# A change to a kernel

A Trainium2 kernel in raw Bass. Each change is traced through the code before it is run; then its result is given, and at the end why.

## The inputs

From the reference program:

~~~python
kernel_name = 'mk_adaln_d2_jaxref_r8_57b593'
~~~

The reference program's inputs, by name, type and shape:

~~~text
L0_attn_hidden_states: float32 [4, 256, 256]
L0_attn_W_qkvz: float32 [256, 12288]
L0_attn_W_ba: float32 [256, 64]
L0_attn_conv_w: float32 [8192, 4]
L0_attn_dt_bias: float32 [32]
L0_attn_A_log: float32 [32]
L0_attn_norm_weight: float32 [128]
L0_attn_W_out: float32 [4096, 256]
L0_ffn_wq_gate: int32 [704, 256]
L0_ffn_s_gate: float32 [704]
L0_ffn_wq_up: int32 [704, 256]
L0_ffn_s_up: float32 [704]
L0_ffn_wq_down: int32 [256, 704]
L0_ffn_s_down: float32 [256]
L0_c: float32 [4, 256]
L0_wmod: float32 [256, 1536]
L1_attn_wq: float32 [256, 256]
L1_attn_wk: float32 [256, 256]
L1_attn_wv: float32 [256, 256]
L1_attn_wo: float32 [256, 256]
L1_ffn_factors: float32 [8, 256, 256]
L1_ffn_bias: float32 [256]
L1_c: float32 [4, 256]
L1_wmod: float32 [256, 1536]
~~~

## The kernel

This version passes the check below. Parts that the changes do not touch are left out, as marked.

~~~python
import concourse.bass as bass
from concourse import mybir
from contextlib import ExitStack
import numpy as np
F32 = mybir.dt.float32
BF16 = mybir.dt.bfloat16
F32R = mybir.dt.float32r
I32 = mybir.dt.int32
ALU = mybir.AluOpType
ACT = mybir.ActivationFunctionType
AX = mybir.AxisListType
B, T, D = 4, 256, 256
P = 128
NC = T // P
NT = B * NC
KC = D // P
NKH, R = 16, 2
NVH = NKH * R
DK = 128
CW = 2 * DK + 2 * R * DK
TAPS = 4
BLK = 32
NBLK = P // BLK
HALF = P // 2
SLOTS = NC * NBLK * B * R
# ... lines 26 to 30 left out
MODS = 6
RING = 2 * B + 1
def build(nc, x_d, wqkvz_d, wba_d, convw_d, dtb_d, alog_d, nw_d, wout_d, wg_d, sg_d, wu_d, su_d, wd_d, sd_d,
# ... lines 34 to 36 left out
    def sem(name):
        if name not in sems:
            sems[name] = outer.enter_context(nc.semaphore(name))
        return sems[name]
    def wait(eng, name, value):
        if isinstance(value, int) and value <= 0:
            return
        eng.wait_ge(sem(name), value)
# ... lines 45 to 51 left out
    with outer:
        def sb(name, shape, dt=F32, ctx=outer):
            return ctx.enter_context(nc.sbuf_tensor(name, shape, dt))
        bank = [outer.enter_context(nc.psum_tensor(f"bank{i}", [P, 512], F32)) for i in range(8)]
        gate_dr = nc.dram_tensor("gate_scratch", [4, B, D], F32, kind="Internal").ap()
        alpha_dr = nc.dram_tensor("alpha_scratch", [NVH, B * T], F32, kind="Internal").ap()
        blkin_dr = nc.dram_tensor("blk_in_scratch", [NBLK, B, NC, R, BLK, BLK], F32, kind="Internal").ap()
        tinv_dr, ttin_dr = (nc.dram_tensor(name, [NBLK, B, NC, R, BLK, BLK], F32, kind="Internal").ap()
# ... lines 60 to 74 left out
        def ln_stats(dve, i, b):
            for t in range(NC * b, NC * (b + 1)):
                nc.vector.bn_stats(stats[:, t, :], x[:, t, :]).then_inc(sem("ln_stats"), 1)
            for t in range(NC * b, NC * (b + 1)):
                dve.wait_ge(sem("ln_stats"), i * NT + t + 1)
                nc.vector.bn_aggr(mv[:, t, :], stats[:, t, :]).then_inc(sem("ln_mv"), 1)
        def ln_norm(dve, i, b):
            dve.wait_ge(sem("ln_rstd"), 2 * (i * B + b + 1))
            for t in range(NC * b, NC * (b + 1)):
                nc.vector.tensor_scalar(xn[:, t, :], x[:, t, :], mv[:, t, 0:1], rstd[:, t:t + 1],
                                        ALU.subtract, ALU.mult).then_inc(sem("ln_norm"), 1)
# ... lines 86 to 92 left out
        def ln_power(pool, i, b):
            ts = slice(NC * b, NC * (b + 1))
            pool.wait_ge(sem("ln_mv"), i * NT + NC * (b + 1))
# ... lines 96 to 101 left out
        def ln_turn(pe, i, b, banks=(0, 1)):
            pe.wait_ge(sem("ln_norm"), i * NT + NC * (b + 1))
# ... lines 104 to 122 left out
        beta = sb("beta", [P, NT, NVH])
        def ba(which):
            return bank[7][:].rearrange("p (n x r) -> p n x r", x=2, r=R)[:, :, which, :]
        with ExitStack() as early:
            rvz = sb("rvz", [P, KC, 2 * R * DK], ctx=early)
            wvz0 = [sb(f"wvz_{half}0", [P, KC, 2 * R * DK], F32R, ctx=early) for half in ("hi", "lo")]
            sqk = [sb(f"sqk{i}", [P, 2, T], ctx=early) for i in range(2)]
            cqk = sb("cqk", [P, 2, T], ctx=early)
            rqk = sb("rqk", [P, KC, 2 * DK], ctx=early)
            wqk = [[sb(f"wqk_{half}{p}", [P, KC, 2 * DK], F32R, ctx=early) for half in ("hi", "lo")] for p in range(2)]
# ... lines 133 to 138 left out
        def part(area, lo, shape, dt=F32):
# ... lines 140 to 142 left out
            a = area[:, lo:lo + n]
# ... lines 144 to 148 left out
        wT, dT = [part(area_a, i * 1536, [KC, HT * P]) for i in range(2)], part(area_a, 2 * 1536, [HT, D])
        wraw, draw = [part(area_b, i * 1536, [HT, D], I32) for i in range(2)], part(area_b, 2 * 1536, [KC, HID], I32)
        wnat, dnat = [part(area_b, i * 1536, [HT, D]) for i in range(2)], part(area_b, 2 * 1536, [KC, HID])
        gsil = part(area_b, 2 * 1536, [2, T])
        wn1, wT1, hT2 = (part(area_c, i * 2048, shape) for i, shape in enumerate(([4, KC, D], [4, KC, D], [KC, B * T])))
        gates = part(area_d, 0, [2, 2, B, D])
        def rows(m):
            return P if m < HT - 1 else HREM
        def residual(ch, t_out, b, branch, layer, m, mark):
            g = gates[:, layer, m, b, :].unsqueeze(1).broadcast_to([P, NC, D])
            nc.vector.wait_ge(sem(f"gate_in{layer}"), 32)
            wait(nc.vector, mark, b)
            ch.after(nc.vector.tensor_tensor(t_out, branch, g, ALU.mult))
            xv = x[:, NC * b:NC * (b + 1), :]
            nc.vector.tensor_tensor(xv, xv, t_out, ALU.add).then_inc(sem(mark), 1)
        acc = xn
        with ExitStack() as s1:
            wvz = [wvz0, [sb(f"wvz_{half}1", [P, KC, 2 * R * DK], F32R, ctx=s1) for half in ("hi", "lo")]]
# ... lines 167 to 173 stand in the diff
            sqq = sb("sqq", [P, T], ctx=s1)
            diag = sb("diag", [P, P], ctx=s1)
# ... lines 176 to 179 left out
            ro = [sb(f"ro{i}", [P, 4], ctx=s1) for i in range(2)]
            rcn = [sb(f"rcn{i}", [P, 2], ctx=s1) for i in range(2)]
            cj = [sb(f"cj{i}", [P, NC, R], ctx=s1) for i in range(2)]
# ... lines 183 to 185 left out
            BP1 = sb("BP1", [P, RING - B, 6 * R, P], ctx=s1)
            def bp_of(kh, b):
# ... lines 188 to 196 stand in the diff
            A2 = sb("A2", [P, 2 * NC * R, HALF], ctx=s1)
            zs = hT[:].rearrange("p k n -> p (k n)").rearrange("p (b c n) -> p b c n", b=B, c=NC)
# ... lines 199 to 206 left out
            rt = sb("rt2", [P, NC, D], ctx=s1)
# ... lines 208 to 215 left out
            gx, gn, gu, gw, gl, gd = (Vs[:].rearrange("p b c h d -> p (b c h d)")[:, i * NT * NVH:(i + 1) * NT * NVH]
                                      .rearrange("p (t h) -> p t h", t=NT) for i in range(6))
            alpT = DT[SLOTS:SLOTS + NVH].rearrange("s j i -> s (j i)")
            gcol = modT[:].rearrange("p l n b -> p (l n b)").rearrange("p (g r) -> p g r", g=4)[:, :, 2 * KC * B:3 * KC * B]
            gabs = sb("gabs", [P, 4, KC * B], ctx=s1)
# ... lines 221 to 227 stand in the diff
            NG = NKH * B
            def shift(kh, b, n):
                dk, bb = divmod(b + n, B)
                return kh + dk, bb
            def exists(kh, b, n):
                return not isinstance(kh, int) or 0 <= B * kh + b + n < NG
            PARTS = ((0, hh), (1, hh), (0, hl))
            def pe_qk(kh, p, b, t):
                if t == 0:
                    if b == 0:
                        wait(nc.tensor, "wqk_split", kh + 1)
                    wait(nc.tensor, "conv_qk", at(kh, b, 6))
                for k in range(KC):
                    for n, (w, h) in enumerate(PARTS):
                        last = nc.tensor.matmul(bQK[:, t * T:(t + 1) * T], wqk[p][w][:, k, t * DK:(t + 1) * DK],
# ... lines 243 to 251 left out
            def pe_gram1(kh, p, b):
# ... lines 253 to 258 left out
                last.then_inc(sem("gram"), 1)
# ... lines 260 to 331 left out
            def pe_solve(kh, p, b, n):
                half = bX[:, n % 2 * 256:n % 2 * 256 + 256]
# ... lines 334 to 472 left out
            def merges(b):
                return b == 0
            def late_z(kh, p, b):
                return beside(kh, p, b, LEAD_VZ - 1) if not merges((b - 1) % B) else None
            def pe_step(kh, p, b):
                qk, gram, vz, vt, last = (beside(kh, p, b, n) for n in (LEAD_QK, LEAD_GRAM, LEAD_VZ, LEAD_VZ - 1, -1))
# ... lines 479 to 550 left out
            def act_silu_qk(kh, p, b):
                wait(nc.scalar, "conv_qk", at(kh, b, 6, 6))
                wait(nc.scalar, "gram", at(kh, b, 1, -1))
# ... lines 554 to 556 left out
                wait(nc.scalar, "gram", at(kh, b, 1))
# ... lines 558 to 566 left out
            def act_vs(kh, p, b):
                wait(nc.scalar, "vt", at(kh, b, 1, 1))
                wait(nc.scalar, "vpow", kh + 1)
# ... lines 570 to 572 left out
            def act_y(kh, p, b, c):
# ... lines 574 to 577 left out
                nc.scalar.activation(Y[:, c], bX[:, n % 2 * 256:n % 2 * 256 + 256].rearrange("p (h d) -> p h d", h=R),
                                     ACT.Copy).then_inc(sem("y"), 1)
            def act_merge_diag(kh):
                wait(nc.scalar, "u_mm", kh * U_MM + 1)
                nc.scalar.activation(A1[:].rearrange("p s n -> p (s n)"), bU[:], ACT.Copy, scale=-1.0).then_inc(sem("u_evac"), 1)
            def act_merge_32(kh):
                wait(nc.scalar, "u_mm", kh * U_MM + 2)
                for dst, r in ((U[32:64, :, :, 0:32], slice(32, 64)), (UT[64:96, :, :, 96:128], slice(64, 96)), (UT[0:32, :, :, 32:64], slice(0, 32))):
                    nc.scalar.activation(dst, bU[r, :].rearrange("p (b m n) -> p b m n", b=B, m=NC * R), ACT.Copy).then_inc(sem("u_evac"), 1)
            def act_merge_low(kh, g):
                wait(nc.scalar, "u_mm", kh * U_MM + 3 + g)
                nc.scalar.activation(A2[64:128].rearrange("p s n -> p (s n)"), bU[64:128, :], ACT.Copy, scale=-1.0).then_inc(sem("u_evac"), 1)
            def act_merge_high(kh, g):
                wait(nc.scalar, "u_mm", kh * U_MM + 4 + g)
                nc.scalar.activation(UT[0:64, 2 * g:2 * g + 2, :, 64:128], bU[0:64, :].rearrange("p (b m n) -> p b m n", b=2, m=NC * R),
                                     ACT.Copy).then_inc(sem("u_evac"), 1)
            def act_ss(kh, p, b):
                wait(nc.scalar, "ro", at(kh, b, 1, -1))
                for c in range(NC):
                    wait(nc.scalar, "og", at(kh, b, 2, c + 1))
                    for h in range(R):
                        n = c * R + h
                        wait(nc.scalar, "ss", at(kh, b, 4, n))
                        nc.scalar.activation(junk[:], og[:, c, h, :], ACT.Square, accum_out=ss[b % 2][:, n:n + 1]).then_inc(sem("ss"), 1)
            def act_ogn(kh, p, b):
                wait(nc.scalar, "ro", at(kh, b, 1, 1))
                wait(nc.scalar, "ot", at(kh, b, 1))
                for c in range(NC):
                    for h in range(R):
                        n = c * R + h
                        nc.scalar.activation(ogn[:, c, h, :], og[:, c, h, 0:DK], ACT.Copy, scale=ro[b % 2][:, n:n + 1]).then_inc(sem("ogn"), 1)
            def act_split_qk(kh, p):
                wait(nc.scalar, f"qk_in{p}", (kh - p) * 16 + 32)
                wait(nc.scalar, "qk_mm", at(kh - 1, 0, 1))
                nc.scalar.activation(wqk[p][0][:], rqk[:], ACT.Copy).then_inc(sem("wqk_high"), 1)
            def act_split_vz(kh, p):
                wait(nc.scalar, f"vz_in{p}", (kh - p) * 16 + 32)
# ... lines 615 to 624 stand in the diff
                wait(nc.scalar, "nw_scaled", 1)
                nc.scalar.activation(OTs[:].rearrange("p h c t -> p (h c t)"), bOT[:], ACT.Copy, scale=nw[:, 0:1]).then_inc(sem("ots"), 1)
            def act_turned_up(j, i, pair):
                wait(nc.scalar, "prep_mm", j + 1)
                n = P + rows(2 * pair + 1)
                nc.scalar.activation(wT[i][:, :, 2 * pair * P:2 * pair * P + n], bank[j % 3][:].rearrange("p (k r) -> p k r", k=KC)[:, :, 0:n],
                                     ACT.Copy).then_inc(sem("prep"), 1)
            def act_turned_down(j, pair):
                wait(nc.scalar, "prep_mm", j + 1)
                for m in (2 * pair, 2 * pair + 1):
                    last = nc.scalar.activation(dT[0:rows(m), m, :], bank[j % 3][0:rows(m), m % 2 * T:m % 2 * T + D], ACT.Copy)
                last.then_inc(sem("prep"), 1)
            def act_turned_w1(j, i):
                wait(nc.scalar, "prep_mm", j + 1)
                nc.scalar.activation(wT1[:, i].rearrange("p k d -> p (k d)"), bank[j % 3][:], ACT.Copy,
                                     scale=-HS if i == 0 else 1.0).then_inc(sem("prep"), 1)
            def act_gate(b, m):
                n, r = HT * b + m, rows(m)
# ... lines 643 to 645 left out
            def act_before_ots(kh, b):
                if kh < NKH - 1:
# ... lines 648 to 651 left out
                elif b == 1:
                    for j in range(3, 6):
                        act_turned_up(j, 1, j - 3)
                elif b == 2:
# ... lines 656 to 658 left out
                else:
                    for j in range(9, 12):
                        act_turned_w1(j, j - 9)
# ... lines 662 to 669 stand in the diff
                    if last:
                        act_ogn(*last)
                    act_merge_diag(kh)
# ... lines 673 to 689 left out
                    if vz:
                        act_silu_z(*vz)
# ... lines 692 to 700 stand in the diff
                        act_vs(*vt)
                    act_ogn(*last)
# ... lines 703 to 709 left out
                    if kh + 1 < NKH and b >= 2:
                        act_turn(kh + 1, b - 2)
                    if qk:
# ... lines 713 to 718 stand in the diff
            def dve_tap(kh, p, b, name, bk, dst, first, s):
                for t in range(2):
# ... lines 721 to 725 left out
                    nc.vector.scalar_tensor_tensor(d, bk[:, t * T:(t + 1) * T - s], cw[p][:, first + t, TAPS - 1 - s:TAPS - s], d,
                                                   ALU.mult, ALU.add).then_inc(sem("conv_" + name), 1)
            def dve_scan(kh, p, b, n):
                if kh == 0:
                    wait(nc.vector, "alb_act", b + 1)
                elif b == 0 and n == 0:
# ... lines 732 to 734 left out
                if n < R:
                    nc.vector.tensor_tensor_scan(E1[i][:, h, :], alb[p][:, h, b * T:(b + 1) * T], eye[:], 0.0,
                                                 ALU.mult, ALU.add).then_inc(sem("scan"), 1)
                else:
                    nc.vector.tensor_tensor_scan(E2[i][:, h, :], alb[p][:, h, b * T + P:(b + 1) * T], ident, 0.0,
                                                 ALU.mult, ALU.add).then_inc(sem("scan"), 1)
            def dve_split_qk(kh, p):
                wait(nc.vector, "wqk_high", kh + 1)
                nc.vector.tensor_tensor(wqk[p][1][:], rqk[:], wqk[p][0][:].bitcast(F32), ALU.subtract).then_inc(sem("wqk_split"), 1)
# ... lines 744 to 757 stand in the diff
                wait(nc.vector, "vpow", kh - 1)
                for c, bk in enumerate((bG1, bG2)):
                    wait(nc.vector, "nrm_k", at(kh, b, 2, c))
                    if c == 1:
                        wait(nc.vector, "gram", at(kh, b, 1, 1))
                    nc.vector.tensor_tensor_reduce(diag[:], bk[:, 0:P], ident, 1.0, 1e-6, ALU.mult, ALU.add,
                                                   nrm[p][:, b, 2 + c:3 + c]).then_inc(sem("nrm_k"), 1)
# ... lines 765 to 772 stand in the diff
                nc.vector.tensor_scalar(nrm[p][:, b, 0:2], bG2[:, 256:258], 1e-6, None, ALU.add).then_inc(sem("nrm_q"), 1)
            def dve_bp(kh, p, b, c):
                i = b % 2
                if c == 0:
                    wait(nc.vector, "cj", at(kh, b, 1, 1))
                    wait(nc.vector, "scan", at(kh, b, 4, 4))
                for h in range(R):
                    if c == 0:
                        dst = bp_of(kh, b).rearrange("p (z n) t -> p z (n t)", z=3)[:, 0:3:2, 2 * h * P:2 * (h + 1) * P]
                        g, e = bG1[:].rearrange("p (x t) -> p x t", x=2), E1[i][:, h, :].unsqueeze(1).broadcast_to([P, 2, T])
                    else:
                        dst = bp_of(kh, b)[:, 2 * R + 2 * h:2 * R + 2 * (h + 1), :]
                        g, e = bG2[:, 0:2 * P].rearrange("p (x t) -> p x t", x=2), E2[i][:, h, :].unsqueeze(1).broadcast_to([P, 2, P])
                    nc.vector.scalar_tensor_tensor(dst, g, cj[i][:, c, h:h + 1], e, ALU.mult, ALU.mult).then_inc(sem("bp"), 1)
            def dve_r2(kh, p, b):
                wait(nc.vector, "x_mm", at(kh, b, 3, 2))
                nc.vector.tensor_tensor(R2[:], Vs[:, b, 1], bX[:, 256:512].rearrange("p (h d) -> p h d", h=R), ALU.subtract).then_inc(sem("r2"), 1)
            def dve_og(kh, p, b):
                for c in range(NC):
# ... lines 792 to 795 left out
                    nc.vector.scalar_tensor_tensor(og[:, c, :, 0:DK], bO[:, c * 256:(c + 1) * 256].rearrange("p (h d) -> p h d", h=R),
                                                   vsc[p][:, b, c:c + 1], zs[:, b, c, :].rearrange("p (h d) -> p h d", h=R), ALU.mult, ALU.mult).then_inc(sem("og"), 1)
# ... lines 798 to 802 left out
            def dve_step(kh, p, b):
                qk, gram, vz, last = (beside(kh, p, b, n) for n in (LEAD_QK, LEAD_GRAM, LEAD_VZ, -1))
# ... lines 805 to 810 left out
                def scans(g, lo, hi):
                    for n in range(lo, hi):
                        dve_scan(*g, n)
                ahead = [beside(kh, p, b, LEAD_GRAM + n) for n in range(3)]
# ... lines 815 to 822 stand in the diff
                    dve_scales(*gram)
                    dve_bp(*gram, 0)
                    dve_nrm_q(*gram)
# ... lines 826 to 848 stand in the diff
                    w, q, sc = wnat[i][0:rows(m), m, :], wraw[i][0:rows(m), m, :], wsc[0:rows(m), i, m:m + 1]
                else:
                    w, q, sc = dnat[:, m, :], draw[:, m, :], wsc[:, 2, m:m + 1]
                nc.vector.tensor_scalar(w, q, -128.0, sc, ALU.add, ALU.mult).then_inc(sem("deq"), 1)
            def dve_hact(b, m):
                n, r = HT * b + m, rows(m)
                wait(nc.vector, "up_mm", n + 1)
                wait(nc.vector, "gsil", n + 1)
                nc.vector.tensor_tensor(hact[b][0:r, m, :], gsil[0:r, n % 2, :], bank[2 + n % 2][0:r, 0:T], ALU.mult).then_inc(sem("hact"), 1)
            def dve_behind(kh, b, ch):
                if kh == NKH - 2 and b >= 2:
                    for m in range(HT):
                        dve_dequant(b - 2, m)
                if kh < NKH - 1:
# ... lines 863 to 868 left out
                if b >= 1:
                    nc.vector.wait_ge(sem(f"x_in{b - 1}"), 32)
                    nc.vector.wait_ge(sem("acc"), at(NKH - 1, b, 1))
# ... lines 872 to 874 left out
            def pool_vpow(kh, p):
# ... lines 876 to 878 left out
                nc.gpsimd.tensor_tensor(vsc[p][:], nrm[p][:], npow[:].unsqueeze(1).broadcast_to([P, B, 4]), ALU.pow).then_inc(sem("vpow"), 1)
            def pool_ro(kh, p, b):
# ... lines 881 to 915 stand in the diff
                wait(nc.sync, "conv_qk", at(kh - 1, 0, 6))
                nc.sync.dma_start(rqk[:], wqkvz_d[:, kh * CW:kh * CW + 2 * DK].rearrange("(k p) n -> p k n", p=P)).then_inc(sem(f"qk_in{p}"), 16)
                nc.sync.dma_start(cw[p][:, 0:2, :], convw_d[0:2 * NKH * P].rearrange("(x g p) s -> p x g s", x=2, p=P)[:, :, kh, :])\
                    .then_inc(sem(f"qk_in{p}"), 16)
            def sp_load_alb(kh):
                p = kh % 2
                if kh == 1:
                    wait(nc.sync, "ln_norm", NT)
                    wait(nc.sync, "alpha_out", 16)
                wait(nc.sync, "scan", at(kh - 1, 0, 4))
                nc.sync.dma_start(alb[p].rearrange("p r t -> p (r t)"),
                                  alpha_dr[kh * R:(kh + 1) * R, :].rearrange("(o r) t -> o (r t)", o=1).broadcast_to([P, R * B * T]))\
                    .then_inc(sem(f"alb_in{p}"), 16)
            def sp_load_vz(kh):
# ... lines 930 to 933 left out
                nc.sync.dma_start(cw[p][:, 2:4, :], convw_d.rearrange("(g p) s -> p g s", p=P)[:, 2 * NKH + kh * R:2 * NKH + (kh + 1) * R, :])\
# ... lines 935 to 938 left out
            def sp_blocks_in(kh, b):
                wait(nc.sync, "bp", at(kh, b, 4, 4))
                wait(nc.sync, "blk_in", kh * 16)
                for n in range(NBLK):
                    r = slice(n * BLK, (n + 1) * BLK)
                    nc.sync.dma_start(blkin_dr[n, b].rearrange("c h j i -> j (c h) i"),
                                      bp_of(kh, b)[r, 0:4 * R:2, r]).then_inc(sem(f"blk_dr{b}"), 16)
# ... lines 946 to 957 stand in the diff
                for g in range(2):
                    nc.sync.dma_start(dr[2 * g:2 * g + 2].rearrange("n b c h j i -> (n b c h) (j i)"),
                                      src[g * SLOTS // 2:(g + 1) * SLOTS // 2].rearrange("s j i -> s (j i)")).then_inc(sem(f"t_out{i}"), 16)
            def sp_blocks_read(kh):
                wait(nc.sync, "y", at(kh, 0, 2))
                wait(nc.sync, "t_out0", (kh + 1) * 32)
                for n in range(NBLK - 1):
                    r = slice(n * BLK, (n + 1) * BLK)
                    nc.sync.dma_start(U[r, :, :, n % 2 * BLK:(n % 2 + 1) * BLK].rearrange("p b m i -> p (b m) i"),
                                      tinv_dr[n].rearrange("b c h j i -> j (b c h) i")).then_inc(sem("t_in0"), 16)
                wait(nc.sync, "t_out1", (kh + 1) * 32)
                for n in range(NBLK):
                    r = slice(n * BLK, (n + 1) * BLK)
                    nc.sync.dma_start(UT[r, :, :, r].rearrange("p b m i -> p (b m) i"),
                                      ttin_dr[n].rearrange("b c h j i -> j (b c h) i")).then_inc(sem("t_in1"), 16)
            block = s1.enter_context(nc.Block())
            @block.sync
            def _(sp):
# ... lines 976 to 978 left out
                sp.dma_start(wmod[:, 0, :, 0:2 * D], wmod_src[0][:, :, 0:2 * D]).then_inc(sem("wmod_in0"), 16)
# ... lines 980 to 987 left out
                sp.dma_start(dtb, dtb_d.rearrange("(o h) -> o h", o=1).broadcast_to([P, NVH])).then_inc(sem("wba_in"), 16)
                sp.dma_start(alog, alog_d.rearrange("(o h) -> o h", o=1).broadcast_to([P, NVH])).then_inc(sem("wba_in"), 16)
                sp.dma_start(nw[:], nw_d.rearrange("(p o) -> p o", o=1)).then_inc(sem("nw_in"), 16)
                sp_load_vz(0)
                for k in range(KC):
                    sp.dma_start(wmod[:, 0, k, 2 * D:MODS * D], wmod_src[0][:, k, 2 * D:MODS * D]).then_inc(sem("wmod_in1"), 16)
# ... lines 994 to 1014 left out
                def load_ffn():
                    sp.wait_ge(sem("qk_mm"), NG)
                    sp.wait_ge(sem("wqk_split"), NKH)
# ... lines 1018 to 1058 left out
                for n in range(4):
                    sp.dma_start(gates[:, n // 2, n % 2].rearrange("p b d -> p (b d)"),
                                 gate_dr[n:n + 1].rearrange("o b d -> o (b d)").broadcast_to([P, B * D])).then_inc(sem(f"gate_in{n // 2}"), 16)
                sp.wait_ge(sem("o"), at(NKH - 1, 0, 2))
# ... lines 1063 to 1190 left out
            def _(act):
                act.wait_ge(sem("c_tr"), 1)
                nc.scalar.activation(csil[:].rearrange("p l k b -> p (l k b)"), bank[2][:, 0:2 * KC * B], ACT.Silu).then_inc(sem("csil"), 1)
                half = KC * B
                def place_mod(l, m, bk=bF):
                    src = bk[:, (l * MODS + m) * half:(l * MODS + m + 1) * half]
                    nc.scalar.activation(modT[:, l, m * KC:(m + 1) * KC, :].rearrange("p k b -> p (k b)"), src,
                                         ACT.Copy, bias=float(m in (1, 4))).then_inc(sem("modT"), 1)
# ... lines 1199 to 1202 left out
                def place_alpha(b):
                    act.wait_ge(sem("alb_mm"), b + 1)
                    nc.scalar.activation(alb[0][:, :, b * T:(b + 1) * T], bank[5 + b % 2][:].rearrange("p (r n) -> p r n", r=R),
                                         ACT.Copy).then_inc(sem("alb_act"), 1)
# ... lines 1207 to 1215 left out
                for b in range(B):
                    ln_place(act, 0, b, 0, 0, 1, (5, 6))
                    act.wait_ge(sem("ln_hT"), KC * (b + 1))
                    nc.scalar.activation(hh[:, :, b * T:(b + 1) * T], hT[:, :, b * T:(b + 1) * T], ACT.Copy).then_inc(sem("hh"), 1)
# ... lines 1220 to 1228 left out
                nc.scalar.activation(beta[:].rearrange("p t (h r) -> p (t h) r", r=R), ba(0), ACT.Sigmoid).then_inc(sem("beta"), 1)
# ... lines 1230 to 1234 left out
                for h in range(2):
                    act.wait_ge(sem("alpha_tr"), h + 1)
                    nc.scalar.activation(alpT[:, h * 512:(h + 1) * 512], bank[4 - h][0:NVH, :], ACT.Copy).then_inc(sem("alpha_t"), 1)
# ... lines 1238 to 1286 left out
            def _(dve):
# ... lines 1288 to 1290 left out
                for b in range(B):
                    dve.wait_ge(sem("hh"), b + 1)
                    bs = slice(b * T, (b + 1) * T)
                    nc.vector.tensor_tensor(hl[:, :, bs], hT[:, :, bs], hh[:, :, bs].bitcast(F32), ALU.subtract).then_inc(sem("hl"), 1)
# ... lines 1295 to 1297 left out
                gc.after(nc.vector.tensor_tensor(gx.rearrange("p t (h r) -> p t h r", r=R), ba(1).rearrange("p (t h) r -> p t h r", t=NT),
                                                 dtb.rearrange("p (h r) -> p h r", r=R).unsqueeze(1).broadcast_to([P, NT, NKH, R]), ALU.add))
                nc.vector.scalar_tensor_tensor(gn, gx, -1.0, gx, ALU.mult, ALU.min).then_inc(sem("g_neg"), 1)
# ... lines 1301 to 1306 left out
                gc.after(nc.vector.scalar_tensor_tensor(gl, gl, 1e-30, gd, ALU.add, ALU.mult))
                gc.after(nc.vector.tensor_tensor(gl, gl, gu, ALU.mult))
                gc.after(nc.vector.scalar_tensor_tensor(gl, gx, 0.0, gl, ALU.max, ALU.add))
                nc.vector.scalar_tensor_tensor(gu, gl, -1.0, ea.unsqueeze(1).broadcast_to([P, NT, NVH]), ALU.mult, ALU.mult)\
# ... lines 1311 to 1317 left out
                def lead_bp(g):
                    kh, b = divmod(g, B)
                    dve_scales(kh, kh, b)
                    dve_bp(kh, kh, b, 0)
                    dve_nrm_q(kh, kh, b)
# ... lines 1323 to 1329 stand in the diff
                lead_scans(0)
                dve.wait_ge(sem("const1"), 1)
                for g in range(1, B):
                    lead_taps(g)
                    lead_bp(g - 1)
                    lead_scans(g)
# ... lines 1336 to 1343 stand in the diff
                    if b:
                        lead_bp(g - 1)
                    if g < LEAD_GRAM:
# ... lines 1347 to 1350 left out
                dve_split_vz(1, 1)
                ch = Chain(dve, "gate_chain")
                dve.wait_ge(sem("modT"), 2 * MODS)
                ch.after(nc.vector.scalar_tensor_tensor(gabs[:], gcol, -1.0, gcol, ALU.mult, ALU.max))
                ch.after(nc.vector.tensor_scalar(gabs[:], gabs[:], 0.25, None, ALU.max))
                ch.after(nc.vector.tensor_scalar(gpos[:], gcol, 0.0, 2.0, ALU.is_ge, ALU.mult))
                nc.vector.scalar_tensor_tensor(gcol, gpos[:], -1.0, gabs[:], ALU.add, ALU.mult).then_inc(sem("gates"), 1)
# ... lines 1358 to 1360 left out
                for kh in range(1, NKH):
# ... lines 1362 to 1392 left out
            def _(pool):
                nc.gpsimd.memset(eye[:], 0.0).then_inc(sem("const"), 1)
                nc.gpsimd.memset(mhalf[:], -0.5).then_inc(sem("const"), 1)
                pool.wait_ge(sem("const"), 2)
# ... lines 1397 to 1408 stand in the diff
                pool.wait_ge(sem("ln_tr"), B)
                nc.gpsimd.memset(acc[:].rearrange("p t d -> p (t d)"), 0.0).then_inc(sem("acc0"), 1)
                def split_low(name, p, r, w):
                    nc.gpsimd.tensor_tensor(w[p][1][:], r[:], w[p][0][:].bitcast(F32), ALU.subtract).then_inc(sem(f"{name}_split"), 1)
                pool.wait_ge(sem("wvz_high"), 1)
# ... lines 1414 to 1423 stand in the diff
                        if kh == NKH - 1 and b:
                            ln_power(pool, 1, b - 1)
# ... lines 1426 to 1430 left out
                for i, first in enumerate((0, HD)):
                    for sign, base in ((1, -first), (-1, first + HD - 1)):
                        nc.gpsimd.affine_select(out=split[:, i], in_=split[:, i], compare_op=ALU.is_ge, fill=0.0, base=base,
                                                pattern=[[-32 * sign, 4]], channel_multiplier=sign).then_inc(sem("split"), 1)
# ... lines 1435 to 1437 left out
                for lo in (0, 2 * P):
                    nc.gpsimd.affine_select(out=amask[:, lo:lo + P], in_=amask[:, lo:lo + P], compare_op=ALU.is_ge, fill=1e30, base=0,
                                            pattern=[[-1, P]], channel_multiplier=1).then_inc(sem("amask"), 1)
                for b in range(B - 1):
                    ln_power(pool, 2, b)
        with ExitStack() as s3:
# ... lines 1444 to 1482 left out
            def _(sp):
                sp.dma_start(fac.rearrange("p r (k e) -> p r k e", k=KC), fac_d.rearrange("r (k p) e -> p r k e", p=P)).then_inc(sem("fac_in"), 16)
                sp.dma_start(biasb[:], bias_d.rearrange("(o e) -> o e", o=1).broadcast_to([P, D])).then_inc(sem("fac_in"), 16)
# ... lines 1486 to 1490 left out
            def _(pool):
# ... lines 1492 to 1496 left out
                def spread_sums(q):
# ... lines 1498 to 1500 left out
                    nc.gpsimd.tensor_copy(rsum[:, m].rearrange("p c (h e) -> p c h e", e=HD),
                                          rcp[:, m].unsqueeze(3).broadcast_to([P, NC, 2 * GR, HD])).then_inc(sem("rsum"), 1)
                def power_and_bias(b):
                    ln_power(pool, 3, b)
                    pool.wait_ge(sem("ln_norm"), 3 * NT + NC * (b + 1))
                    pool.wait_ge(sem("mix_rows"), 2)
                    xv = x[:, NC * b:NC * (b + 1), :]
                    nc.gpsimd.tensor_tensor(xv, xv, gbias[:, b, :].unsqueeze(1).broadcast_to([P, NC, D]), ALU.add).then_inc(sem("biased"), 1)
# ... lines 1509 to 1519 left out
                nc.gpsimd.tensor_scalar(gscale[:], gates[:, 1, 1], float(RANK) ** -0.5, None, ALU.mult).then_inc(sem("mix_rows"), 1)
                nc.gpsimd.tensor_tensor(gbias[:], gates[:, 1, 1], biasb[:].unsqueeze(1).broadcast_to([P, B, D]), ALU.mult).then_inc(sem("mix_rows"), 1)
# ... lines 1522 to 1527 left out
            def _(dve):
# ... lines 1529 to 1547 left out
                def piece_copies(g, j):
# ... lines 1549 to 1552 left out
                    src, cols = bank[j][:, 3 * P:4 * P], slice(b * T + c * P, b * T + (c + 1) * P)
# ... lines 1554 to 1568 left out
                def divided(q):
# ... lines 1570 to 1574 left out
                    nc.vector.tensor_tensor(atT[:, m, :], bank[6 + m][:, 0:T], rTs[:], ALU.mult).then_inc(sem("attn"), 1)
# ... lines 1576 to 1614 left out
            def _(act):
                for m in range(KC):
                    act.wait_ge(sem("first_mm"), 2 + 2 * m)
                    nc.scalar.activation(kp[:, m, 0:T], bank[5 - 2 * m][:, 0:T], ACT.Copy).then_inc(sem("first_act"), 1)
# ... lines 1619 to 1631 left out
                for k in range(NG + 1):
                    for j in range(GR):
                        if k < NG:
                            exponents(GR * k + j)
                        if k >= 1:
# ... lines 1637 to 1639 left out
                            nc.scalar.activation(probT[:, n % NBT, :], bank[4 + n % 2][:, 0:3 * P], ACT.Copy).then_inc(sem("pt"), 1)
# ... lines 1641 to 1649 left out
            def _(pe):
# ... lines 1651 to 1665 left out
                def scores(n):
                    wait(pe, "masked", 2 * n)
                    wait(pe, "piece", PPG * min(n // GR, GB * (B - 1)))
                    for c in range(NC):
                        lo, w = (0, P) if c == 0 else (P, 2 * P)
# ... lines 1671 to 1790 left out
~~~

## The check

Each version is built for the chip and then run in the instruction-level simulator with its race detector on. The run must end, and the outputs must be finite and agree with the reference within bounds. A version can fail by a data race, a semaphore race, a deadlock, NaN or inf, wrong values, a read of memory that it has not written, or a refusal by the build. The simulator fills memory that was never written with NaN and refuses most reads of bytes that still belong to an earlier tile.

## Change 1, to the kernel above

~~~diff
--- before.py
+++ after.py
@@ -167,7 +167,6 @@
             wo = [sb(f"wo{p}", [P, R, D], ctx=s1) for p in range(2)]
             alb = [alb0[:], x[:].rearrange("p t d -> p (t d)").rearrange("p (r n) -> p r n", r=R)]
             cw = [sb(f"cw{p}", [P, 4, TAPS], ctx=s1) for p in range(2)]
-            bet = [sb(f"bet{p}", [P, NT, R], ctx=s1) for p in range(2)]
             nw = sb("nw", [P, 1], ctx=s1)
             ones = sb("ones", [P, 1], ctx=s1)
             npow = sb("npow", [P, 4], ctx=s1)
@@ -188,9 +187,10 @@
                 n = (kh * B + b + RING - 1) % RING
                 return BP0[:, n] if n < B else BP1[:, n - B]
             DT = sb("DT", [2 * SLOTS, BLK, BLK], ctx=s1)
-            Dm, Tt = DT[0:SLOTS], DT[SLOTS:2 * SLOTS]
-            Tn = sb("Tn", [SLOTS, BLK, BLK], ctx=s1)
-            tmp = sb("tmp", [SLOTS, 256], ctx=s1)
+            Tn = sb("Tn", [2 * SLOTS, BLK, BLK], ctx=s1)
+            tmp = sb("tmp", [2 * SLOTS, 256], ctx=s1)
+            def own(tile, kh):
+                return tile[kh % 2 * SLOTS:(kh % 2 + 1) * SLOTS]
             U = sb("U", [P, B, NC * R, HALF], ctx=s1)
             UT = sb("UT", [P, B, NC * R, P], ctx=s1)
             A1 = sb("A1", [P, B * NC * R, BLK], ctx=s1)
@@ -221,7 +221,10 @@
             gpos = sb("gpos", [P, 4, KC * B], ctx=s1)
             bQK, bG1, bG2, bV, bVT, bF, bX, bO = bank
             bZ, bOT, bU = bV, bVT, bO
-            NTS = 2 + 2 * (BLK - 1)
+            def t_base(kh):
+                return kh * 2 * (BLK - 1) + max(kh - 2, 0)
+            def t_rows(kh, rows):
+                return t_base(kh) + (1 if kh >= 2 else 0) + 2 * rows
             def at(kh, b, per, k=0):
                 return kh * (B * per) + (b * per + k)
             LEAD_QK, LEAD_GRAM, LEAD_VZ = 2 * B + 1, 2 * B, 3
@@ -615,10 +618,10 @@
                 wait(nc.scalar, "z_mm", at(kh - 1, 0, 1))
                 nc.scalar.activation(wvz[p][0][:], rvz[:], ACT.Copy).then_inc(sem("wvz_high"), 1)
             def act_turn(kh, half):
-                wait(nc.scalar, "t_step", kh * NTS + (2 + BLK - 2 if half == 0 else NTS))
-                wait(nc.scalar, "t_out1", kh * 32)
+                wait(nc.scalar, "t_step", t_rows(kh, BLK // 2 - 1 if half == 0 else BLK - 1))
+                wait(nc.scalar, "t_out1", (kh - 1) * 32)
                 rows = slice(half * BLK // 2, (half + 1) * BLK // 2)
-                nc.scalar.activation(Tt[:, :, rows], Tn[:, rows, :].rearrange("s j i -> s i j"), ACT.Copy).then_inc(sem("t_turned"), 1)
+                nc.scalar.activation(own(DT, kh)[:, :, rows], own(Tn, kh)[:, rows, :].rearrange("s j i -> s i j"), ACT.Copy).then_inc(sem("t_turned"), 1)
             def act_ots(kh, p, b):
                 wait(nc.scalar, "ot", at(kh, b, 1, 1))
                 wait(nc.scalar, "f", at(kh, b, 1))
@@ -662,8 +665,6 @@
             def act_step(kh, p, b):
                 qk, vz, vt, last = (beside(kh, p, b, n) for n in (LEAD_QK, LEAD_VZ, LEAD_VZ - 1, -1))
                 zl = late_z(kh, p, b)
-                if last and merges(last[2]):
-                    act_ss(*last)
                 if merges(b):
                     if zl:
                         act_silu_z(*zl)
@@ -692,9 +693,12 @@
                     act_y(kh, p, b, 1)
                     if vt:
                         act_vs(*vt)
-                    splits(kh, p, b, act_split_qk, act_split_vz)
+                    if kh + 3 < NKH:
+                        act_split_qk(kh + 3, 1 - p)
                 else:
                     act_y(kh, p, b, 0)
+                    if merges(last[2]):
+                        act_ss(*last)
                     if zl:
                         act_silu_z(*zl)
                     if vt:
@@ -713,6 +717,8 @@
                         act_silu_qk(*qk)
                     if vz:
                         act_silu_v(*vz)
+                    if b == 1 and kh + 2 < NKH:
+                        act_split_vz(kh + 2, p)
                     act_ss(kh, p, b)
                     if kh == NKH - 1 and b == B - 1:
                         act_turned_w1(12, 3)
@@ -744,14 +750,6 @@
             def dve_split_vz(kh, p):
                 wait(nc.vector, "wvz_high", kh + 1)
                 nc.vector.tensor_tensor(wvz[p][1][:], rvz[:], wvz[p][0][:].bitcast(F32), ALU.subtract).then_inc(sem("wvz_split"), 1)
-            def splits(kh, p, b, split_qk, split_vz):
-                if kh and exists(kh + 1, 0, 0):
-                    split_vz(kh + 1, 1 - p)
-                if exists(kh + 3, 0, 0):
-                    split_qk(kh + 3, 1 - p)
-            def dve_bet(kh, p):
-                src = beta[:, :, kh * R:kh * R + R] if isinstance(kh, int) else beta[:, :, bass.ds(kh * R, R)]
-                nc.vector.tensor_copy(bet[p][:], src).then_inc(sem("bet"), 1)
             def dve_scales(kh, p, b):
                 i = b % 2
                 wait(nc.vector, "gram_k0", at(kh, b, 1, 1))
@@ -765,8 +763,7 @@
                 wait(nc.vector, "nrm_k", at(kh, b, 2, 2))
                 nc.vector.reciprocal(rcn[i][:], nrm[p][:, b, 2:4]).then_inc(sem("rcn"), 1)
                 wait(nc.vector, "rcn", at(kh, b, 1, 1))
-                wait(nc.vector, "bet", kh + 1)
-                nc.vector.tensor_tensor(cj[i][:], bet[p][:, NC * b:NC * (b + 1), :], rcn[i][:].unsqueeze(2).broadcast_to([P, NC, R]),
+                nc.vector.tensor_tensor(cj[i][:], beta[:, NC * b:NC * (b + 1), kh * R:(kh + 1) * R], rcn[i][:].unsqueeze(2).broadcast_to([P, NC, R]),
                                         ALU.mult).then_inc(sem("cj"), 1)
             def dve_nrm_q(kh, p, b):
                 wait(nc.vector, "gram", at(kh, b, 1, 1))
@@ -815,8 +812,6 @@
                 def scans_ahead(n, lo=0, hi=2 * R):
                     if ahead[n]:
                         scans(ahead[n], lo, hi)
-                if gram and gram[2] == 0:
-                    dve_bet(gram[0], gram[1])
                 if gram:
                     if merges(b):
                         scans_ahead(0)
@@ -826,23 +821,28 @@
                     dve_bp(*gram, 1)
                 if not merges(b):
                     if b == 1:
-                        scans_ahead(2, 0, R)
+                        scans_ahead(1, R)
                     dve_r2(kh, p, b)
-                    if b == 2:
-                        scans_ahead(1, R, 2 * R)
+                    if b == 1:
+                        scans_ahead(2, 0, 1)
+                    elif b == 2:
+                        scans_ahead(1, 1)
                 for taps in (taps_v, taps_qk) if merges(b) else (taps_qk, taps_v):
                     for n in range(1, TAPS):
                         taps(n)
                 if not merges(b):
                     dve_og(kh, p, b)
+                if merges(b):
+                    scans_ahead(1, 0, R)
                 if last:
                     dve_acc(*last)
                 if merges(b):
-                    scans_ahead(1)
                     dve_r2(kh, p, b)
-                    scans_ahead(2)
-                    splits(kh, p, b, dve_split_qk, dve_split_vz)
+                    scans_ahead(1, R)
+                    scans_ahead(2, 0, R)
                     dve_og(kh, p, b)
+                if b == B - 1 and kh + 2 < NKH:
+                    dve_split_vz(kh + 2, p)
             def dve_dequant(i, m):
                 wait(nc.vector, "ffn_w_in", 160)
                 if i < 2:
@@ -881,35 +881,44 @@
                 wait(nc.gpsimd, "ss", at(kh, b, 4, 4))
                 wait(nc.gpsimd, "ogn", at(kh, b, 4, -4))
                 nc.gpsimd.tensor_tensor(ro[b % 2][:], ss[b % 2][:], mhalf[:, 0:4], ALU.pow).then_inc(sem("ro"), 1)
-            SPLIT = ((0, 14), (14, 18), (18, 25), (25, BLK - 1))
+            SPLIT = ((0, 14), (14, 17), (17, 24), (24, BLK - 1))
+            def pool_split_qk(kh, p):
+                wait(nc.gpsimd, "wqk_high", kh + 1)
+                nc.gpsimd.tensor_tensor(wqk[p][1][:], rqk[:], wqk[p][0][:].bitcast(F32), ALU.subtract).then_inc(sem("wqk_split"), 1)
             def pool_step_done(ins, value):
                 ins.then_inc(sem("t_step"), 1)
                 wait(nc.gpsimd, "t_step", value)
             def pool_inverse_start(kh):
-                wait(nc.gpsimd, "t_out0", kh * 32)
-                wait(nc.gpsimd, "t_turned", 2 * kh)
-                pool_step_done(nc.gpsimd.memset(Tn[:], 0.0), kh * NTS + 1)
-                pool_step_done(nc.gpsimd.affine_select(out=Tn[:], in_=Tn[:], compare_op=ALU.not_equal, fill=1.0, base=0,
-                                                       pattern=[[1, BLK], [-1, BLK]], channel_multiplier=0), kh * NTS + 2)
+                T = own(Tn, kh)
+                wait(nc.gpsimd, "t_out0", (kh - 1) * 32)
+                wait(nc.gpsimd, "t_turned", 2 * (kh - 1))
+                pool_step_done(nc.gpsimd.affine_select(out=T, in_=T, compare_op=ALU.is_ge, fill=0.0, base=0,
+                                                       pattern=[[-1, BLK], [1, BLK]], channel_multiplier=0), t_rows(kh, 0))
             def pool_inverse(kh, lo, hi):
-                if lo == 0 and hi > 0:
+                D, T, tk = own(DT, kh), own(Tn, kh), own(tmp, kh)
+                if lo == 0:
                     wait(nc.gpsimd, "blk_in", (kh + 1) * 16)
                 for j in range(lo, hi):
                     r, c = BLK - 1 - j, j + 1
-                    t = tmp[:, 0:r * c].rearrange("p (i c) -> p i c", c=c)
-                    pool_step_done(nc.gpsimd.tensor_tensor(t, Dm[:, j, j + 1:BLK].unsqueeze(2).broadcast_to([SLOTS, r, c]),
-                                                           Tn[:, j, 0:c].unsqueeze(1).broadcast_to([SLOTS, r, c]), ALU.mult),
-                                   kh * NTS + 2 * j + 3)
-                    pool_step_done(nc.gpsimd.tensor_tensor(Tn[:, j + 1:BLK, 0:c], Tn[:, j + 1:BLK, 0:c], t, ALU.subtract),
-                                   kh * NTS + 2 * j + 4)
+                    t = tk[:, 0:r * c].rearrange("p (i c) -> p i c", c=c)
+                    pool_step_done(nc.gpsimd.tensor_tensor(t, D[:, j, j + 1:BLK].unsqueeze(2).broadcast_to([SLOTS, r, c]),
+                                                           T[:, j, 0:c].unsqueeze(1).broadcast_to([SLOTS, r, c]), ALU.mult),
+                                   t_rows(kh, j) + 1)
+                    pool_step_done(nc.gpsimd.tensor_tensor(T[:, j + 1:BLK, 0:c], T[:, j + 1:BLK, 0:c], t, ALU.subtract),
+                                   t_rows(kh, j + 1))
             def pool_step(kh, p, b):
                 if kh + 1 < NKH:
                     pool_inverse(kh + 1, *SPLIT[b])
                 if b == B - 1 and kh + 2 < NKH:
                     pool_inverse_start(kh + 2)
                 pool_ro(kh, p, b)
+                wait(nc.gpsimd, "ro", at(kh, b, 1, 1))
                 if b == 0 and kh + 1 < NKH:
                     pool_vpow(kh + 1, 1 - p)
+                    wait(nc.gpsimd, "vpow", kh + 2)
+                if b == 0 and kh + 3 < NKH:
+                    pool_split_qk(kh + 3, 1 - p)
+                    wait(nc.gpsimd, "wqk_split", kh + 4)
             def sp_load_qk(kh):
                 p = kh % 2
                 wait(nc.sync, "wqk_split", kh)
@@ -946,12 +955,13 @@
             def sp_blocks_turn(kh):
                 for b in range(B):
                     wait(nc.sync, f"blk_dr{b}", (kh + 1) * 16 * NBLK)
-                wait(nc.sync, "t_step", kh * NTS)
-                nc.sync.dma_start(Dm.rearrange("s j i -> s (j i)"), blkin_dr.rearrange("n b c h j i -> (n b c h) (j i)")).then_inc(sem("blk_in"), 16)
+                wait(nc.sync, "t_step", t_base(kh - 1))
+                wait(nc.sync, "t_out1", (kh - 1) * 32)
+                nc.sync.dma_start(own(DT, kh).rearrange("s j i -> s (j i)"), blkin_dr.rearrange("n b c h j i -> (n b c h) (j i)")).then_inc(sem("blk_in"), 16)
             def sp_blocks_out(kh, i):
-                dr, src = ((tinv_dr, Tn[:]), (ttin_dr, Tt))[i]
+                dr, src = ((tinv_dr, own(Tn, kh)), (ttin_dr, own(DT, kh)))[i]
                 if i == 0:
-                    wait(nc.sync, "t_step", (kh + 1) * NTS)
+                    wait(nc.sync, "t_step", t_base(kh + 1))
                 else:
                     wait(nc.sync, "t_turned", 2 * (kh + 1))
                 wait(nc.sync, f"t_in{i}", kh * (48, 64)[i])
@@ -1323,7 +1333,6 @@
                     dve_bp(kh, kh, b, 1)
                 lead_taps(0)
                 dve.wait_ge(sem("beta"), 1)
-                dve_bet(0, 0)
                 nc.vector.memset(bU[:], 0.0).then_inc(sem("u_zero"), 1)
                 dve.wait_ge(sem("nw_in"), 16)
                 nc.vector.tensor_scalar(nw[:], nw[:], float(DK) ** 0.5, None, ALU.mult).then_inc(sem("nw_scaled"), 1)
@@ -1336,8 +1345,6 @@
                 lead_bp(B - 1)
                 for g in range(B, LEAD_QK):
                     b = g - B
-                    if b == 0:
-                        dve_bet(1, 1)
                     if g == 2 * B:
                         dve_split_qk(2, 0)
                     lead_taps(g)
@@ -1397,12 +1404,14 @@
                 nc.gpsimd.affine_select(out=eye[:, 0:P], in_=eye[:, 0:P], compare_op=ALU.not_equal, fill=1.0, base=0,
                                         pattern=[[-1, P]], channel_multiplier=1).then_inc(sem("const"), 1)
                 n = 0
-                for t, v in ((ones[:], 1.0), (npow[:, 0:2], -0.5), (npow[:, 2:4], 0.5),
+                for t, v in ((Tn[:], 0.0), (ones[:], 1.0), (npow[:, 0:2], -0.5), (npow[:, 2:4], 0.5),
                              (og[:, :, :, DK:DK + 1], (DK * DK * 1e-6) ** 0.5)):
                     nc.gpsimd.memset(t, v).then_inc(sem("const1a"), 1)
                     n += 1
                 pool.wait_ge(sem("const1a"), n)
                 nc.gpsimd.memset(tmp[:], 0.0).then_inc(sem("const1"), 1)
+                nc.gpsimd.affine_select(out=Tn[:], in_=Tn[:], compare_op=ALU.not_equal, fill=1.0, base=0,
+                                        pattern=[[1, BLK], [-1, BLK]], channel_multiplier=0).then_inc(sem("tn_eye"), 1)
                 for t in (U, UT):
                     nc.gpsimd.memset(t[:].rearrange("p b u t -> p (b u t)"), 0.0).then_inc(sem("zero"), 1)
                 ln_pool(pool, 0)
@@ -1414,10 +1423,9 @@
                 split_low("wvz", 0, rvz, wvz)
                 pool.wait_ge(sem("wqk_high"), 2)
                 split_low("wqk", 1, rqk, wqk)
-                pool_inverse_start(0)
                 pool_vpow(0, 0)
+                pool.wait_ge(sem("tn_eye"), 1)
                 pool_inverse(0, 0, BLK - 1)
-                pool_inverse_start(1)
                 for kh in range(NKH):
                     for b in range(B):
                         pool_step(kh, kh % 2, b)
~~~

### Trace

1. The diff, hunk by hunk.
 - `bet` tiles leave.
 - `Dm`/`Tt` leave. `Tn` becomes [128,32,32], `tmp` [128,256], and `own(tile, kh)` picks partitions 0:64 or 64:128 by parity (SLOTS = 2*4*4*2 = 64).
 - `NTS` becomes `t_base`/`t_rows` for `t_step`.
 - `act_turn` writes into `own(DT, kh)`, with new `t_step` and `t_out1` values.
 - `act_ss` of a merge step moves to step b=1, after `act_y(kh, p, b, 0)`.
 - ACT: qk split stays at b=0, vz split goes to b=1 for head kh+2.
 - DVE: `splits` and `dve_bet` leave; `cj` reads `beta`; scans are redistributed; `dve_split_vz(kh + 2, p)` sits at b=3.
 - Pool: new SPLIT, `pool_split_qk`, a one-instruction `pool_inverse_start`, and waits on `ro` and `vpow`.
 - Sync: `sp_blocks_turn`/`sp_blocks_out` use halves.
 - Lead-in: `dve_bet` calls go, `Tn` is cleared and given its diagonal once, and two starts go.

2. `t_step` numbers. Heads 0 and 1 have no start: 62 increments each. t_base(1)=62, t_base(2)=124. Head 2: the start waits t_rows(2,0)=125, step j=0 waits 126 and 127, and the last waits t_rows(2,31)=124+1+62=187, which is t_base(3)=186+1. Head 15 ends at t_base(16)=992+14=1006, and 62*2+63*14=1006. Issue order in `pool_step` at b=3 is inverse(kh+1, 24..31), then start(kh+2), so values rise in that order. SPLIT covers 0..31 without a gap. Closed.

3. Does the shortened start restore the identity? Rows of `Tn` at step j are written only at `T[:, j + 1:BLK, 0:c]`, strictly below the diagonal. The select value is -row+col, kept where >= 0, filled with 0 below. Diagonal ones and upper zeros, set by `memset` and the `tn_eye` select over all 128 partitions, survive. The memset is counted in `const1a` and Pool waits for n=5 before that select; `pool.wait_ge(sem("tn_eye"), 1)` precedes head 0. Head 1 uses the other half of the same cleared tile. Closed.

4. Before start(kh) rewrites the half of head kh-2: `t_out0` at (kh-1)*32 covers heads 0..kh-2 stored, and `t_turned` at 2*(kh-1) covers both ACT reads. kh=2: 32 and 2, head 0 exactly. Closed by those two waits.

5. Does the transposed result overwrite D while Pool still reads it? The first `act_turn` waits t_rows(kh,15), for head 0 the value 30, when j=0..14 are finished. Row 15 is last changed at j=14, so rows 0:16 of `Tn` are final. ACT writes DT columns 0:16 over all rows; Pool from j=15 reads `D[:, j, j + 1:BLK]`, columns 16 and up. Disjoint elements. The second half waits t_rows(kh,31). Shapes are [64,32,16] on both sides, with both operands starting at partition 0 or 64. Closed.

6. `sp_blocks_turn(kh)` overwrites the half of head kh-2. Its Pool reads end at t_base(kh-1), and the store of its transposed result at `t_out1` (kh-1)*32; both are waited. For kh=0 and 1 these are zero or negative, and `wait` returns. Can two loads share `blk_in` in flight now that the `t_step` wait is one head weaker? `sp_blocks_in(kh, b)` waits `blk_in` at kh*16 before it feeds `blk_dr`, which `sp_blocks_turn(kh)` requires in full, so the earlier load has landed. Closed.

7. `alpT = DT[SLOTS:SLOTS + NVH]` is now in head 1's D half. Head 1's blocks need `bp` of head 1, hence its scans, hence `alb[1]`, whose load follows `wait(nc.sync, "alpha_out", 16)`. The reader of `alpT` is finished. Closed.

8. Scans, with s = 4kh. b=0: group s+8 fully, s+9 n=0,1 then 2,3, s+10 n=0,1. b=1: `scans_ahead(1, R)` is s+10 n=2,3; `scans_ahead(2, 0, 1)` is s+11 n=0. b=2: `scans_ahead(1, 1)` is s+11 n=1..3. Next b=0 begins at s+12. Each group gets four in order, and each is complete before its own `dve_bp` (s+10 at b=2, s+11 at b=3). E1[0] of s+10 is written after bp(s+8) earlier in the step; E1[1] of s+11 follows bp(s+9). The exact waits inside `dve_scan` are left out. The order fits.

9. `cj` reads `beta[:, NC*b:NC*(b+1), kh*R:(kh+1)*R]`, shape [128,2,2], as `bet` had. `dve.wait_ge(sem("beta"), 1)` comes before the first `lead_bp`. Slices are plain integers under the Python loops. Closed.

10. Merge-step squares. `pool_ro(kh, 0)` needs `ss`, now produced by ACT in step (kh,1). Does ACT there need Pool first? `act_y` needs PE; `act_vs` takes (kh,3) and wants `vpow` kh+1, given by Pool at (kh-1,0); `act_ogn` follows `act_ss` and wants ro(kh,0). Pool's prior work at (kh,0) is rows 0..14 of head kh+1, loaded earlier. The ACT turn at b=2 needs 15 rows, given by Pool at (kh,1) from SPLIT (14,17), ahead of that step's `ro`. No cycle. At b=1 `last` always exists. The `ss` sequence is kept, since (kh,1) follows (kh,0) in ACT order.

11. qk split. ACT raises `wqk_high` to kh+4 at (kh,0), before (kh,1), so the Pool wait adds no cycle. PE first uses head kh+3 at step (kh,3), as LEAD_QK=9. Counts: head 2 by DVE in the lead, head 3 by Pool at kh=0, head 15 at kh=12. Can the Pool increment overtake the DVE one? `sp_load_qk(3)` waits `wqk_split` 3, and `wqk_high` 4 depends on that load, so no. `rqk` is reloaded only after the Pool read, by the same wait. The operands are SBUF tiles, which Pool may reach; the Trainium skill's PSUM page bars only PSUM to it.

12. vz split. ACT at (kh,1) waits `z_mm` (kh+1)*4, every z of head kh; the last is (kh,3), made at step (kh,0) by LEAD_VZ=3 and the merge branch. `act_silu_v(*vz)` comes before it in the steps, so v(kh,3) is finished too. DVE takes `wvz_high` kh+3 at (kh,3); PE first needs head kh+2 at (kh+1,1). Heads 2..15 are each split once, kh=0..13. The open question is whether Sync issues `sp_load_vz(kh + 2)` before any wait that only a step after (kh,1) can satisfy; the Sync loop is left out. A load placed behind the blocks of step (kh,3) would hang; no printed line shows that, and the old split let `rvz` be free from (kh,0) on.

13. Per-partition space of `Tn` and `tmp` is unchanged (4096 and 1024 bytes), and `bet` frees some.

14. Weighing: the riskiest new access is ACT writing into D beside Pool, closed by the column split in step 5. The remaining doubt is the hidden place of the vz load in step 12, which would be a hang. The printed lines show no fault, so the forecast is a pass.

Verdict before the run: it passes the check (chance of passing: 75 in 100).

### Result

The version passed the check. It also gave the right result on a Trainium2 chip.

## Why change 1 passed

A near version failed with a data race:

~~~text
RaceCondition: Serialization hazard (Pool instruction with Q7 core 4 reading SBUF partitions 64-79 then Pool instruction with Q7 core 0 reading SBUF partitions 64-79): the earlier instruction is Pool instruction #122 and engine Pool is only synchronized with Pool instructions through #119 when the current instruction issues; two Q7 cores both reading, or both writing, the same 16 SBUF partitions at the same time can corrupt data and hang the Pool engine (seen on trn2 hardware). Make the Pool engine wait for the earlier instruction's completion before it issues the current one.
Earlier instruction:
[cut]
~~~

From that version to this one:

~~~diff
--- before.py
+++ after.py
@@ -913,8 +913,11 @@
                     pool_inverse_start(kh + 2)
                 pool_ro(kh, p, b)
+                wait(nc.gpsimd, "ro", at(kh, b, 1, 1))
                 if b == 0 and kh + 1 < NKH:
                     pool_vpow(kh + 1, 1 - p)
+                    wait(nc.gpsimd, "vpow", kh + 2)
                 if b == 0 and kh + 3 < NKH:
                     pool_split_qk(kh + 3, 1 - p)
+                    wait(nc.gpsimd, "wqk_split", kh + 4)
             def sp_load_qk(kh):
                 p = kh % 2
~~~

The delicate place is `own(tile, kh)`. For an odd head, `pool_inverse` works on operands that start at partition 64. Q7 cores are counted from the operand's start partition, so core 0 reads partitions 64-79 there. In a full-width Pool instruction that is core 4's share.

The message states the rule: two cores must not both read, or both write, the same 16 partitions at once. The Trainium skill's GPSIMD page adds that consecutive Pool instructions are no barrier between cores.

The inverse steps wait for themselves through `pool_step_done`. The full-width `pool_ro`, `pool_vpow` and `pool_split_qk` had no such wait in the near version. Its instruction #122, with Pool synchronized only through #119, is likely the `pool_split_qk` of an even head's step at `b == 0`, after `ro` and `vpow`. The later instruction is likely the next odd-head multiply.

Three lines close this: `wait(nc.gpsimd, "ro", at(kh, b, 1, 1))`, `wait(nc.gpsimd, "vpow", kh + 2)` and `wait(nc.gpsimd, "wqk_split", kh + 4)`. The first also covers the steps with `b` from 1 to 3. In the lead-in, `pool_vpow(0, 0)` is followed by `pool_inverse(0, 0, BLK - 1)`, which starts at partition 0 and keeps the core map.

The trace in hindsight. The forecast was right. One detail is false: step 1 says that the `act_ss` of a merge step moves to step b=1, and step 10 that `ss` is now produced there. The removed `if last and merges(last[2]):` already ran it at the start of that step, so it only moves later within step b=1. The sound steps 2 to 6 decided it, on the `t_step` counts and the reuse of the halves, but the real risk was missed. Steps 5 and 11 noted the start partition 64 and the Pool split without asking which Q7 core reads partitions 64-79, and steps 10 and 11 treated the waits between ACT and Pool only as a question of cycles. Step 14 ranked ACT's write into D as the riskiest access; the near run failed elsewhere. The pass settles step 12's doubt, which rested on the left-out Sync loop: no hang occurs. It also settles step 8's left-out waits inside `dve_scan` as far as the check goes.

To carry over. When a change moves Pool work to operands starting at another partition, list the neighbouring Pool instructions with a different start. Check that Pool waits for the earlier one's completion wherever two cores would share 16 partitions.
